# A change to a kernel

A Trainium2 kernel in raw Bass for eight cores. Each change is traced through the code before it is run; then its result is given, and at the end why.

## The inputs

The reference program's inputs, by name, type and shape, before any split over the cores:

~~~text
x: float32 [4, 512, 128]
ctx_768: float32 [4, 77, 96]
mask_BxS2_bk0: bool [4, 77]
mask_BxS2_bf1: bool [4, 77]
L0_attn_A_log: float32 [64]
L0_attn_WB: float32 [64, 128]
L0_attn_WC: float32 [128, 64]
L0_attn_D: float32 [128]
L0_attn_Wg: float32 [64, 128]
L0_attn_bg: float32 [64]
L0_attn_Wout: float32 [128, 128]
L0_attn_bout: float32 [128]
L0_attn_gamma: float32 [128]
L0_attn_beta: float32 [128]
L0_xattn_Wq: float32 [128, 128]
L0_xattn_Wk: float32 [96, 128]
L0_xattn_Wv: float32 [96, 128]
L0_xattn_Wo: float32 [128, 128]
L0_ffn_k0: bool [256, 512]
L0_ffn_k1: bool [512, 512]
L0_ffn_k2: bool [512, 128]
L0_ffn_s0: float32 []
L0_ffn_s1: float32 []
L0_ffn_s2: float32 []
L1_attn_Wk: float32 [128, 128]
L1_attn_bk: float32 [128]
L1_attn_Wv: float32 [128, 128]
L1_attn_bv: float32 [128]
L1_attn_ln_g: float32 [128]
L1_attn_ln_b: float32 [128]
L1_attn_Wo: float32 [128, 128]
L1_attn_bo: float32 [128]
L1_xattn_Wq: float32 [128, 1024]
L1_xattn_Wk: float32 [96, 1024]
L1_xattn_Wv: float32 [96, 1024]
L1_xattn_Wo: float32 [1024, 128]
L1_xattn_bo: float32 [128]
L1_ffn_w_router: float32 [128, 8]
L1_ffn_wi: float32 [8, 128, 512]
L1_ffn_wo: float32 [8, 512, 128]
L2_attn_ln1_w: float32 [128]
L2_attn_ln1_b: float32 [128]
L2_attn_q_w: float32 [128, 128]
L2_attn_q_b: float32 [128]
L2_attn_k_w: float32 [128, 128]
L2_attn_k_b: float32 [128]
L2_attn_v_w: float32 [128, 128]
L2_attn_v_b: float32 [128]
L2_attn_o_w: float32 [128, 128]
L2_attn_o_b: float32 [128]
L2_attn_ln2_w: float32 [128]
L2_attn_ln2_b: float32 [128]
L2_attn_fc_w: float32 [512, 128]
L2_attn_fc_b: float32 [512]
L2_attn_proj_w: float32 [128, 512]
L2_attn_proj_b: float32 [128]
L2_xattn_ln_x_g: float32 [96]
L2_xattn_ln_x_b: float32 [96]
L2_xattn_ln_l_g: float32 [128]
L2_xattn_ln_l_b: float32 [128]
L2_xattn_qn_g: float32 [64]
L2_xattn_kn_g: float32 [64]
L2_xattn_Wq: float32 [128, 128]
L2_xattn_Wkv: float32 [256, 96]
L2_xattn_Wlkv: float32 [256, 128]
L2_xattn_Wo: float32 [128, 128]
L2_xattn_bo: float32 [128]
L2_ffn_W1: float32 [8, 128, 512]
L2_ffn_b1: float32 [8, 512]
L2_ffn_W2: float32 [8, 512, 128]
L2_ffn_b2: float32 [8, 128]
L2_ffn_Wr: float32 [128, 8]
L2_ffn_br: float32 [8]
L3_attn_w_qkv: float32 [384, 128]
L3_attn_w_r1: float32 [128, 128]
L3_attn_b_r1: float32 [128]
L3_attn_w_r2: float32 [1, 128]
L3_attn_b_r2: float32 [1]
L3_attn_w_out: float32 [128, 128]
L3_attn_b_out: float32 [128]
L3_xattn_Wq: float32 [128, 128]
L3_xattn_Wk: float32 [96, 128]
L3_xattn_Wv: float32 [96, 128]
L3_xattn_Wo: float32 [128, 128]
L3_ffn_w_gate: float32 [512, 128]
L3_ffn_w_up: float32 [512, 128]
L3_ffn_w_down: float32 [128, 512]
~~~

## The kernel

This version passes the check below. Parts that the changes do not touch are left out, as marked.

~~~python
from contextlib import ExitStack
import concourse.bass as bass
from concourse import mybir
F32 = mybir.dt.float32
BF16 = mybir.dt.bfloat16
F32R = mybir.dt.float32r
U8 = mybir.dt.uint8
I32 = mybir.dt.int32
ALU = mybir.AluOpType
ACT = mybir.ActivationFunctionType
AX = mybir.AxisListType
CORES = 8
B, T, D = 4, 512, 128
P = 128
SIGNALS = 54
NT = T // P
# ... lines 17 to 23 left out
FC = FF // P
# ... lines 25 to 29 left out
ALL, SERVED = (REF, OWN, REF_MATE, OWN_MATE), (REF, OWN)
# ... lines 31 to 86 left out
        self.L = range(len(X))
        per = 8 // len(X)
        self.ps = [k.psum[:, per * j:per * (j + 1), :] for j in self.L]
class Net:
    def __init__(self, nc, stack, dram):
        self.nc, self.stack, self.dram = nc, stack, dram
        self.w, self.loaded, self.group = {}, {}, {}
        self.layer_no = 0
        for group, columns in WEIGHTS.items():
# ... lines 96 to 110 left out
        self.psum = stack.enter_context(nc.psum_tensor("psum", [P, 8, 512], F32))
# ... lines 112 to 122 left out
        self.ident16 = self.sb("ident_bf16", [P, P], BF16)
# ... lines 124 to 128 left out
        self.unseen = self.sb("unseen_bf16", [P, 4, P], BF16)
# ... lines 130 to 148 left out
    def sb(self, name, shape, dtype=F32):
        return self.stack.enter_context(self.nc.sbuf_tensor(name, shape, dtype))
    def sem(self, name):
        return self.stack.enter_context(self.nc.semaphore(name))
# ... lines 153 to 156 left out
        self.group[group] = tile
# ... lines 158 to 168 left out
        for group in groups:
# ... lines 170 to 174 left out
    def tmp(self, name, shape, dtype=F32):
        return self.layer.enter_context(self.nc.sbuf_tensor(f"{name}_{self.layer_no}", shape, dtype))
LN_SIGNALS = " ln_var ln_rs"
def variances(dve, c, S, src, st, n_rows, tiles, L, eps=None, first=None, twice=False):
# ... lines 179 to 208 left out
def normalise(dve, S, src, out, st, done, L, n_rows=P, tiles=NT, base=0):
    for j in L:
        dve.wait_ge(S["ln_rs"], base + j + 1)
# ... lines 212 to 215 left out
def vector_layernorm(dve, c, S, src, out, st, done, L, n_rows=P, tiles=NT, base=0, eps=None):
    variances(dve, c, S, src, st, n_rows, tiles, L, eps)
    normalise(dve, S, src, out, st, done, L, n_rows, tiles, base)
def pool_layernorm(k, pool, S, st, L, n_rows=P, tiles=NT, base=0):
    for j in L:
# ... lines 221 to 233 stand in the diff
        self.ready_from, self.tile_scale, self.y_at, self.turned = ready_from, tile_scale, y_at, turned
        self.in_sbuf, self.row, self.y_sb = in_sbuf, row, y_sb
        self.width = io.nt * P
        self.Y = ([v[:, 0:self.width].rearrange("p (t n) -> p t n", t=io.nt) for v in yT] if yT is not None else
                  [k.tmp(f"tail_y{j}", [P, io.nt, D])[:, :, :] for j in io.L])
    def add_bias(self, pool):
        for j in self.io.L:
            x = self.io.X[j][:, :, :]
            pool.tensor_tensor(x, x, rep(self.row, 1, self.io.nt), ALU.add).then_inc(self.S["tail_bias"], 1)
    def scalar(self, act):
        S, io = self.S, self.io
        if self.via is not None and not self.in_sbuf:
            for j in io.L:
                act.wait_ge(S[self.ready], self.ready_from + j + 1)
                act.activation(self.yT[j][:, 0:self.width], io.ps[j][:, self.via, 0:self.width], ACT.Identity,
                               bias=self.bias, scale=1.0).then_inc(S["tail_yT_sb"], 1)
        if self.turned:
            for j in io.L:
                act.wait_ge(S["tail_xT"], j + 1)
                if self.following is not None:
                    gain, shift = self.following[1:]
                    act.activation(io.XT[j], io.ps[j][:, self.bank_x, 0:self.width], ACT.Identity, bias=shift, scale=gain)
                else:
                    act.activation(io.XT[j], io.ps[j][:, self.bank_x, 0:self.width], ACT.Copy)
    def tensor(self, pe):
        k, S, io = self.k, self.S, self.io
        if self.via is not None:
            for j in io.L:
                pe.wait_ge(S["tail_yT_sb"], j + 1)
                for t in range(io.nt):
# ... lines 264 to 269 stand in the diff
                for t in range(io.nt):
                    x = io.X[j][:, t, :] if self.following is None else self.following[0][j][:, t, :]
                    ins = pe.transpose(io.ps[j][:, self.bank_x, t * P:(t + 1) * P], x, k.w["ident"])
                ins.then_inc(S["tail_xT"], 1)
    def vector(self, dve, c):
        S, io = self.S, self.io
        def add(j):
            name, each, before = self.y_at
            if self.y_sb is not None:
                dve.wait_ge(S[self.y_sb[j][1]], self.y_sb[j][2])
            else:
                dve.wait_ge(S[name], before + (j + 1) * each)
            if self.row is not None:
                dve.wait_ge(S["tail_bias"], j + 1)
            y = io.ps[j][:, self.bank, 0:self.width] if self.y_sb is None else self.y_sb[j][0]
# ... lines 285 to 307 left out
        for j in io.L:
            dve.wait_ge(S["ln_rs"], self.base + j + 1)
# ... lines 310 to 320 left out
        pool_layernorm(self.k, pool, self.S, self.st, self.io.L, tiles=self.io.nt, base=self.base)
# ... lines 322 to 326 left out
        self.k, self.S, self.st, self.io, self.y, self.xT = k, S, st, io, y, xT
# ... lines 328 to 344 left out
        S, io, st, Y = self.S, self.io, self.st[j], self.out
# ... lines 346 to 370 left out
        pool_layernorm(self.k, pool, self.S, self.st, [j], tiles=self.io.nt)
# ... lines 372 to 413 left out
    S = k.signals("filled above mixed x_in xT")
    io = k.lanes(ALL)
# ... lines 416 to 480 left out
class KeyTables:
    HG = 4
    GROUPS, WIDE, SC, LC = H // HG, HG * DH, HG * CTX, len(ALL) * CTX
    RUNS = -(-SC // P)
# ... lines 485 to 492 left out
        self.k, self.io, self.S, self.wk, self.wv = k, io, S, wk, wv
# ... lines 494 to 506 left out
        k, S = self.k, self.S
# ... lines 508 to 514 left out
    def copy_projected(self, act):
        k, S = self.k, self.S
        act.wait_ge(S["prep_k"], 1)
        act.activation(self.k_all[:, :], k.psum[:, 3, 0:self.LC], ACT.Copy).then_inc(S["prep_k_sb"], 1)
        act.wait_ge(S["prep_v"], 1)
        act.activation(self.V[:, :, :].rearrange("p j n -> p (j n)"), k.psum[0:CTX, 7, :], ACT.Copy).then_inc(S["prep_v_sb"], 1)
    def pick(self, pe):
        k, S = self.k, self.S
# ... lines 523 to 532 left out
    def copy_keys(self, act):
        for g in range(self.GROUPS):
            act.wait_ge(self.S["prep_picked"], g + 1)
            act.activation(self.keys[:, g, :], self.k.psum[:, 2 * g, 0:self.LC], ACT.Copy).then_inc(self.S["prep_keys"], 1)
    def place(self, pe, b):
        k, S = self.k, self.S
# ... lines 539 to 556 left out
        k, S = self.k, self.S
# ... lines 558 to 562 left out
        k, S = self.k, self.S
# ... lines 564 to 572 left out
        k, S, table = self.k, self.S, self.table
# ... lines 574 to 582 left out
        S = self.S
# ... lines 584 to 589 left out
        k, S, low = self.k, self.S, 64
# ... lines 591 to 604 left out
def l0_state_space(k, io, raw):
    nc, w = k.nc, k.w
    L, ps, X, XT = io.L, io.ps, io.X, io.XT
    S = k.signals("pre gate scanned hT_ps hT h_tok hn hnT_ps hnT y step"
                  + LN_SIGNALS + TAIL_SIGNALS + KeyTables.SIGNALS)
    with k.scratch():
        st = [k.tmp(f"stats{j}", [P, NT, 10]) for j in L]
# ... lines 612 to 615 left out
        gate = [k.tmp(f"gate{p}", [P, T]) for p in pairs]
        states = [k.tmp(f"states{p}", [P, T]) for p in pairs]
# ... lines 618 to 624 stand in the diff
            def _(sp):
                sp.wait_ge(k.contexts_loaded, 16 * (4 + 2 * 2 + 1))
            @block.tensor
            def _(pe):
# ... lines 629 to 641 left out
                for j in L:
                    pe.wait_ge(S["hT"], j + 1)
# ... lines 644 to 688 left out
            def _(dve):
# ... lines 690 to 703 left out
                for j in L:
                    dve.wait_ge(S["hT_ps"], j + 1)
                    dve.scalar_tensor_tensor(out=hT[j][:, :], in0=XT[j][:, :], scalar=D1[:, :],
                                             in1=ps[j][:, 0, :], op0=ALU.mult,
                                             op1=ALU.add).then_inc(S["hT"], 1)
# ... lines 709 to 726 left out
def two_sweep_attention(k, io, wq, wo, group):
    nc, w = k.nc, k.w
    L, X, XT, nt = io.L, io.X, io.XT, io.nt
    T = nt * P
# ... lines 731 to 733 left out
    RUNS = -(-SC // P)
# ... lines 735 to 740 left out
    UNITS = nt * GROUPS
# ... lines 742 to 744 left out
    last = len(L) - 1
    WEIGH_AT, TAKE_AT, BY_TOKEN_AT, DIVIDE_AT, TURN_AT, OUT_AT, PROJECT_AT = 2, 2, 3, 4, 5, 6, 7
    STEPS_AT, TURN_X_AT, X_AT = (8, 9, 10, 10, 12), 13, 14
    S = k.signals("kblock_pool q_in q_ps q_high q_low q_parts2 q_parts3 picked warm "
                  "no_parts scores max high nmax_parts turned nmaxT st exp "
                  "pv taken by_token inv attn attn_ps outT step" + LN_SIGNALS + END_SIGNALS)
    prep = k.prep
    table, keys, one_head, kblock, head_of, VA = prep.table, prep.keys, prep.one_head, prep.kblock, prep.head_of, prep.VA
    bank = lambda n: k.psum[:, n, :]
# ... lines 754 to 763 left out
    def ended(s, at):
        j, rest = divmod(s - at, PER)
        return j - 1 if rest == 0 and 1 <= j <= len(L) else None
# ... lines 767 to 769 left out
    with k.scratch():
        st = [k.tmp(f"stats{j}", [P, nt, 10]) for j in L]
# ... lines 772 to 786 left out
        with nc.Block(no_gpsimd_drain=True) as block:
# ... lines 788 to 799 left out
            def _(pe):
# ... lines 801 to 818 left out
                def maxima(j, u, n):
# ... lines 820 to 827 left out
                    if n < 2:
                        pe.wait_ge(S["q_low"], min(n, last) + 1)
# ... lines 830 to 834 left out
                def turn_maxima(j):
# ... lines 836 to 845 left out
                    ins.then_inc(S["turned"], 1)
                def scores_by_key(s):
# ... lines 848 to 854 left out
                    else:
                        pe.wait_ge(S["q_low"], min(2 + s, last) + 1)
# ... lines 857 to 923 left out
            def _(act):
# ... lines 925 to 939 left out
                for s in range(-LEAD, SLOTS + X_AT + 1):
                    j = turning(s, 2)
                    if j is not None:
                        act.wait_ge(S["turned"], j + 1)
# ... lines 944 to 958 left out
                    if j is not None:
# ... lines 960 to 962 left out
                        act.activation(weighed, k.psum[:, 4:6, 0:T], ACT.Copy).then_inc(S["taken"], 1)
# ... lines 964 to 1012 left out
            def _(pool):
# ... lines 1014 to 1027 left out
                for s in range(-LEAD, SLOTS + X_AT + 1):
                    j = turning(s, 0)
                    if j is not None:
                        pool.wait_ge(S["max"], UNITS * (j + 1))
                        if j >= 2:
                            pool.wait_ge(S["turned"], j - 1)
# ... lines 1034 to 1043 left out
def narrow_attention(k, io, wq, wk, wv, wo, group, mask=None):
# ... lines 1045 to 1047 left out
    L, X, XT, nt = io.L, io.X, io.XT, io.nt
    T = nt * P
# ... lines 1050 to 1056 left out
    RUNS = -(-SC // P)
# ... lines 1058 to 1062 left out
    S = k.signals("padded qT_ps qT masked scores max less exp sums inv norm pT_ps pT wv_ps outT y "
                  "yT step" + LN_SIGNALS + END_SIGNALS)
    bank = lambda n: k.psum[:, n, :]
# ... lines 1066 to 1072 left out
    def ended(s, r):
        j, rest = divmod(s - r, PER)
        return j - 1 if rest == 0 and 1 <= j <= len(L) else None
    Y_AT, YT_AT, TURN_Y_AT, STEPS_AT, TURN_X_AT, X_AT = 7, 8, 9, (10, 11, 12, 13, 15), 17, 18
    last = len(L) - 1
    y_bank = lambda j: bank(0 if j == last else 7)
    with k.scratch():
        st = [k.tmp(f"stats{j}", [P, nt, 10]) for j in L]
# ... lines 1081 to 1087 left out
        yT = k.tmp("yT", [P, T])
# ... lines 1089 to 1093 left out
        with nc.Block(no_gpsimd_drain=True) as block:
            @block.tensor
            def _(pe):
# ... lines 1097 to 1132 left out
                def project(j):
                    pe.wait_ge(S["outT"], j + 1)
                    if 1 <= j < last:
# ... lines 1136 to 1138 left out
                for s in range(-6, U + X_AT + 1):
# ... lines 1140 to 1145 left out
                        weigh(g)
                    if ended(s, Y_AT) is not None:
# ... lines 1148 to 1153 stand in the diff
            def _(act):
                for j in L:
                    act.wait_ge(S["qT_ps"], j + 1)
                    act.activation(qT[j][:, :], bank(4 + j)[:, 0:T], ACT.Copy, scale=float(DH) ** -0.5).then_inc(S["qT"], 1)
                for s in range(-3, U + X_AT + 1):
# ... lines 1159 to 1187 left out
                    if j is not None:
# ... lines 1189 to 1191 left out
                        act.activation(yT[:, :], y_bank(j)[:, 0:T], ACT.Copy).then_inc(S["yT"], 1)
# ... lines 1193 to 1244 left out
def l0_signs(k, io):
    nc, w = k.nc, k.w
    L, XT = io.L, io.XT
    PARTS = 2
    BANKS = 6
    S = k.signals("product high low low_x yT step" + LN_SIGNALS + END_SIGNALS)
    bank = lambda n: k.psum[:, n, :]
# ... lines 1252 to 1265 left out
    def ended(s, turns):
        kind, j, _ = item(s - turns)
        return j if kind == "y" else None
    TURN_Y_AT, STEPS_AT, ROOT_AT, X_AT = 1, (2, 3, 3, 4, 5), 4, 12
    def turned(s, later):
        for j in L:
            if s - later == place[("y", j, 0)] + (11 if j + 4 <= len(L) else 7):
                return j
    with k.scratch():
        st = [k.tmp(f"stats{j}", [P, NT, 10]) for j in L]
        parts = {"x": k.tmp("x_parts", [P, 2, PARTS, 1, T], F32R), "h1": k.tmp("h1_parts", [P, 2, PARTS, FC, T], F32R),
                 "h2": k.tmp("h2_parts", [P, 2, PARTS, FC, T], F32R)}
        yT = k.tmp("yT", [P, T])[:, :]
# ... lines 1279 to 1285 left out
        with nc.Block(no_gpsimd_drain=True) as block:
            @block.tensor
            def _(pe):
                k.have(pe, "const")
                def product(s):
# ... lines 1291 to 1304 left out
                    for c in range(chunks):
                        wait_for_parts(pe, before, j, c)
                        for a in range(PARTS):
# ... lines 1308 to 1317 stand in the diff
            def _(act):
                k.have(act, "vec")
                for s in range(N + X_AT + 1):
# ... lines 1321 to 1329 left out
                    if kind == "y":
# ... lines 1331 to 1333 left out
                        act.activation(yT, y_bank(j), ACT.Copy, scale=k.scale_size[:, 1:2]).then_inc(S["yT"], 1)
                    if turned(s, 1) is not None:
# ... lines 1336 to 1360 left out
    for group in AFTER_L0:
# ... lines 1362 to 1384 left out
class Fold:
    FIRST = (0, 5, 10, H)
    RUNS = -(-H * CTX // P)
# ... lines 1388 to 1403 left out
        self.vo_from = self.qk_from + H
# ... lines 1405 to 1440 left out
def l1_quaternion(k, io, fold):
    nc, w = k.nc, k.w
    L, ps, X, XT = io.L, io.ps, io.X, io.XT
    NQ = NT * D // 4
    S = k.signals("biases conjugated retrieved_dve kv_ps key_in val_in sq norm2 root normed folding folded zeros spaced bound memory n n_ps nT y "
                  "step pool_step" + LN_SIGNALS + TAIL_SIGNALS)
    last = len(L) - 1
    with k.scratch():
        st = [k.tmp(f"stats{j}", [P, NT, 10]) for j in L]
# ... lines 1450 to 1458 left out
        nT = [v[:, :, :].rearrange("p c n -> p (c n)") for v in sq]
# ... lines 1460 to 1466 stand in the diff
            return ap.rearrange("p t (c q) -> p t c q", c=4)
# ... lines 1468 to 1470 left out
        LATE = fold.GROUPS
        fold_bank = lambda n: ps[n % len(L)][:, 1, :]
        with nc.Block(no_gpsimd_drain=True) as block:
            @block.tensor
            def _(pe):
# ... lines 1476 to 1482 left out
                def folds(a, b):
                    for n in range(a, b):
# ... lines 1485 to 1487 left out
                        else:
# ... lines 1489 to 1494 stand in the diff
                    b = bound[j][:, :, :].rearrange("p c (t q) -> p c t q", t=NT)
# ... lines 1496 to 1503 left out
                folds(fold.vo_from, fold.vo_from + fold.GROUPS)
                memory_of(2)
# ... lines 1506 to 1511 stand in the diff
                        for t in range(NT):
# ... lines 1513 to 1523 left out
                folds(fold.chunks - LATE, fold.chunks)
                pe.wait_ge(S["folded"], fold.chunks)
                tail.tensor(pe)
            @block.scalar
            def _(act):
# ... lines 1529 to 1536 left out
                act.activation(fold.spaced_ctx, k.ctxT_all[:, :, :], ACT.Copy).then_inc(S["spaced"], 1)
                def keep(a, b):
                    for n in range(a, b):
                        act.wait_ge(S["folding"], n + 1)
                        fold.keep(act, n, fold_bank(n)).then_inc(S["folded"], 1)
# ... lines 1542 to 1610 left out
            def _(pool):
                c = Chain(pool, S["pool_step"])
                pool.memset(fold.spaced, 0.0).then_inc(S["zeros"], 1)
                k.have(pool, "rows")
                for a, row in enumerate((w["bk1"], w["bv1"])):
                    pool.tensor_copy(biases[:, a, :].rearrange("p (c q) -> p c q", c=4),
                                     row.rearrange("p (q c) -> p c q", c=4)).then_inc(S["biases"], 1)
# ... lines 1618 to 1621 left out
def wide_attention(k, io, fold):
    nc, w = k.nc, k.w
    L, X, XT, nt = io.L, io.X, io.XT, io.nt
    QK, VO, RUNS, FIRST, RUN, GROUPS = fold.QK, fold.VO, fold.RUNS, fold.FIRST, fold.RUN, fold.GROUPS
# ... lines 1626 to 1632 left out
    S = k.signals("padded scores max less exp sums inv norm pT_ps pT "
                  "used y yT step" + LN_SIGNALS + END_SIGNALS)
    bank = lambda n: k.psum[:, n, :]
# ... lines 1636 to 1641 left out
        before = u - PER
        return before + 1 if unit(u)[1] == GROUPS - 1 else before + nt + 1
    def ended(s, at):
        j, rest = divmod(s - at, PER)
        return j - 1 if rest == 0 and 1 <= j <= len(L) else None
# ... lines 1647 to 1650 left out
    with k.scratch():
        st = [k.tmp(f"stats{j}", [P, nt, 10]) for j in L]
# ... lines 1653 to 1657 left out
        yT = k.tmp("yT", [P, T])[:, :]
# ... lines 1659 to 1663 left out
        with nc.Block(no_gpsimd_drain=True) as block:
# ... lines 1665 to 1669 left out
            def _(pe):
# ... lines 1671 to 1690 left out
                def share(g, b):
                    j, hg = divmod(g, GROUPS)
                    i = RUN[hg] + b
                    last = RUNS - 1
# ... lines 1695 to 1699 left out
                    pe.matmul(bank(6 + j % 2), VO[j][0:rows, i * P:(i + 1) * P], pT[0:rows, g % 2, b, :],
                              start=(i == 0), stop=(i == last)).then_inc(S["y" if i == last else "used"], 1)
                pe.wait_ge(S["padded"], 1)
                for s in range(-6, U + 20):
# ... lines 1704 to 1708 left out
                    if 0 <= g < len(L) * GROUPS and b < runs_of[g % GROUPS]:
# ... lines 1710 to 1715 stand in the diff
            def _(act):
                act.activation(early[:, :], w["headmask"], ACT.Exp)
                k.have(act, "vec")
                for s in range(-3, U + 20):
# ... lines 1720 to 1745 left out
                    if j is not None:
# ... lines 1747 to 1749 left out
                        act.activation(yT, bank(6 + j % 2), ACT.Identity, bias=w["xbo1"],
                                       scale=1.0).then_inc(S["yT"], 1)
# ... lines 1752 to 1802 left out
def l1_mixture(k, io, served):
    nc, w = k.nc, k.w
    ps, X, XT, L = io.ps, io.X, io.XT, served.L
# ... lines 1806 to 1809 left out
    S = k.signals("logits less exp masks cum disp taken xin h_ps h eo_ps eo gates gd gd2 ct_ps ct y_tile step"
                  + LN_SIGNALS + TAIL_SIGNALS + TWICE_SIGNALS)
    bank = lambda n: k.psum[:, n, :]
    with k.scratch():
        st = [k.tmp(f"stats{j}", [P, NT, 12]) for j in L]
# ... lines 1815 to 1826 left out
        eo = room[0:CAP, 0:NL * E * D].rearrange("p (l e n) -> p l e n", l=NL, e=E)
# ... lines 1828 to 1834 stand in the diff
        with nc.Block(no_gpsimd_drain=True) as block:
            @block.tensor
            def _(pe):
                k.have(pe, "L1", "L1wi", "L1wo", "const")
                for j in io.L:
                    for t in range(NT):
                        at = (NT * j + t) * E
# ... lines 1842 to 1853 stand in the diff
                    for half in range(2):
# ... lines 1855 to 1888 left out
                for i in range(NB):
# ... lines 1890 to 1899 left out
                    ins.then_inc(S["y_tile"], 1)
                tail.tensor(pe)
            @block.scalar
            def _(act):
# ... lines 1904 to 1918 left out
                for e in range(E):
                    act.wait_ge(S["h_ps"], e + 1)
                    act.activation(hid[:, e, :, :].rearrange("p (a c) n -> p a (c n)", a=2),
                                   k.psum[:, 4 * (e % 2):4 * (e % 2) + 2, 0:2 * NL * CAP], ACT.Relu).then_inc(S["h"], 1)
                for i in range(NB):
                    act.wait_ge(S["ct_ps"], i + 1)
                    if i >= 2:
                        act.wait_ge(S["y_tile"], i - 1)
                    act.activation(ct[:, i % 2, :].rearrange("p (a n) -> p a n", a=2),
                                   k.psum[0:CAP, 4 * (i % 2):4 * (i % 2) + 2, :], ACT.Copy).then_inc(S["ct"], 1)
# ... lines 1929 to 2008 left out
class ExpertRows:
    def __init__(self, k, S):
        self.k, self.S = k, S
# ... lines 2012 to 2020 left out
    def scalar(self, act):
        k, S, w = self.k, self.S, self.k.w
# ... lines 2023 to 2034 left out
        act.activation(self.b1[:, :], k.psum[0:E * FC, 0, 0:P], ACT.Copy).then_inc(S["b1_turned"], 1)
        act.wait_ge(S["rest_ps"], 1)
        act.wait_ge(S["b2_sum"], 1)
        act.activation(self.rest[:, :], k.psum[:, 6, 0:E], ACT.Identity, bias=self.b2[:, :], scale=1.0).then_inc(S["rest"], 1)
        act.wait_ge(S["rows_ps"], 1)
        act.activation(self.rows[:, :].rearrange("p (b n) -> p b n", n=4 * P), k.psum[0:3, 4:6, :], ACT.Copy).then_inc(S["rows"], 1)
    def tensor(self, pe):
        k, S, w = self.k, self.S, self.k.w
        W2 = k.group["L2w2"]
        pe.transpose(k.psum[0:E * FC, 0, 0:P], w["b1"], w["ident"]).then_inc(S["b1_ps"], 1)
# ... lines 2045 to 2062 left out
        S, out, left = self.S, self.parts[:, :, :], self.left[:, :]
# ... lines 2064 to 2071 left out
def l2_linear_attention(k, io):
    nc, w = k.nc, k.w
    L, ps, X, XT = io.L, io.ps, io.X, io.XT
    VW = DH + 1
    SHARE = {"pool": (0, 7), "dve": (7, H)}
    S = k.signals("qkv_ps z expz qk vones q_in relu_b1 b2_sum others others_b1 b1_ps b1_turned rows_ps rows rest_ps rest rest_high rest_left rest_mid rest_parts kv_in kv_prod inner inner_pool attn a_ps aT x_ob o_tok x1 n2 n2_ps n2T fc_ps h "
                  "y step" + LN_SIGNALS + TAIL_SIGNALS + TWICE_SIGNALS + LastContext.SIGNALS)
    following = LastContext(k, S)
    with k.scratch():
        hT = [k.group["L1wi"][:, j * FC * T:(j + 1) * FC * T].rearrange("p (c n) -> p c n", c=FC) for j in L]
        st = [k.tmp(f"stats{j}", [P, NT, 12]) for j in L]
        xn = [k.tmp(f"xn{j}", [P, NT, D]) for j in L]
        xnT = [k.tmp(f"xnT{j}", [P, T]) for j in L]
        z = [k.tmp(f"z{j}", [P, NT, 2 * D]) for j in L]
        ez = [k.tmp(f"ez{j}", [P, NT, 2 * D]) for j in L]
        rz = [hT[j][:, 2:4, :].rearrange("p c n -> p (c n)").rearrange("p (t n) -> p t n", t=NT) for j in L]
# ... lines 2088 to 2091 left out
        o = [k.tmp(f"o{j}", [P, H, VW]) for j in L]
        rs = [k.psum[:, 1, j * H:(j + 1) * H] for j in L]
# ... lines 2094 to 2100 stand in the diff
            t, j = i // 2, i % 2
            a, b = SHARE[share]
# ... lines 2103 to 2107 left out
        following.scratch()
        with nc.Block(no_gpsimd_drain=True) as block:
            @block.sync
            def _(sp):
                for group in ("L2w1", "L2w2"):
                    sp.dma_start(k.group[group][:, :], k.dram[group]).then_inc(k.loaded[group], 16)
                table.sync(sp)
                sp.wait_ge(k.b1_written, 16)
# ... lines 2116 to 2121 stand in the diff
                                        start=True, stop=True)
                    ins.then_inc(S["qkv_ps"], 1)
                pe.wait_ge(S["qk"], 2)
# ... lines 2125 to 2130 stand in the diff
                        ins = pe.transpose(ps[j][:, 0, t * P:(t + 1) * P], attn[j][:, t, :], w["ident"])
                    ins.then_inc(S["a_ps"], 1)
                for j in L:
                    pe.wait_ge(S["aT"], j + 1)
                    for t in range(NT):
# ... lines 2136 to 2141 stand in the diff
                        ins = pe.transpose(ps[j][:, 0, t * P:(t + 1) * P], xn[j][:, t, :], w["ident"])
                    ins.then_inc(S["n2_ps"], 1)
                for f in range(FC):
                    for j in L:
# ... lines 2146 to 2148 left out
                        pe.matmul(ps[j][:, f % 2, :], w["fc"][:, f * P:(f + 1) * P], xnT[j][:, :],
                                  start=True, stop=True).then_inc(S["fc_ps"], 1)
                for j in L:
                    pe.wait_ge(S["h"], 2 * (FC - 1) + j + 1)
                    for t in range(NT):
                        for f in range(FC):
                            ins = pe.matmul(ps[j][:, 2, t * P:(t + 1) * P], hT[j][:, f, t * P:(t + 1) * P],
                                            w["proj"][:, f * P:(f + 1) * P], start=(f == 0), stop=(f == FC - 1))
                    ins.then_inc(S["y"], 1)
                tail.tensor(pe)
            @block.scalar
            def _(act):
# ... lines 2161 to 2171 left out
                for j in L:
                    act.wait_ge(S["a_ps"], j + 1)
                    act.activation(xnT[j][:, :], ps[j][:, 0, :], ACT.Copy).then_inc(S["aT"], 1)
# ... lines 2175 to 2270 left out
class LastContext:
# ... lines 2272 to 2274 left out
    RUNS = -(-HG * CTX // P)
    SIGNALS = " last_zeros last_mover last_kT last_values last_placed_ps last_placed"
    def __init__(self, k, S):
        self.k, self.S = k, S
# ... lines 2279 to 2283 left out
        self.before = self.HG * CTX - CTX
# ... lines 2285 to 2289 left out
    def scalar_keys(self, act):
        k, S = self.k, self.S
# ... lines 2292 to 2294 left out
        act.activation(self.V[:, :], k.psum[0:CTX, 2, P:2 * P], ACT.Copy).then_inc(S["last_values"], 1)
        for h in range(H):
            act.activation(self.kblock[:, h, :], k.psum[:, 2, 0:CTX], ACT.Copy, scale=k.w["headmask"][:, h:h + 1])
    def scalar_values(self, act):
        act.wait_ge(self.S["last_placed_ps"], 1)
        act.activation(self.VA[:, :, :, :, :].rearrange("p b g j n -> p (b g j n)"),
                       self.k.psum[:, 5, 0:self.RUNS * P], ACT.Copy).then_inc(self.S["last_placed"], 1)
    def tensor_keys(self, pe):
        k, S, w = self.k, self.S, self.k.w
        context = k.ctxT[OWN]
        k.have(pe, "ctxw")
        pe.matmul(k.psum[:, 2, 0:CTX], w["xk3"], context, start=True, stop=True).then_inc(S["last_kT"], 1)
        pe.matmul(k.psum[0:CTX, 2, P:2 * P], context, w["xv3"], start=True, stop=True).then_inc(S["last_kT"], 1)
    def tensor_values(self, pe):
        k, S = self.k, self.S
# ... lines 2310 to 2318 left out
class SortedRows:
    TOKENS = 2 * T
    TILES = (TOKENS + E * (P - 1)) // P
    ROW = D + 4
# ... lines 2323 to 2327 left out
def l2_perceiver(k, io):
    nc, w = k.nc, k.w
    L, ps, X, XT = io.L, io.ps, io.X, io.XT
    KEYS = T + CTX
    UNITS = 2 * NT * 2
    S = k.signals("zeros cn cn_ps cnT ckv_ps ckv qkv_ps v sq rms root inv_c c_rms qk ck q_ps q_sb k_sb scl mask scores max "
                  "exp pT_ps pT pTc pv attn a_ps aT y blank step" + LN_SIGNALS + TAIL_SIGNALS)
    with k.scratch():
        st = [k.tmp(f"stats{j}", [P, NT, 10]) for j in L]
# ... lines 2337 to 2339 left out
        xn = [k.tmp(f"xn{j}", [P, NT, D]) for j in L]
        xnT = [k.tmp(f"xnT{j}", [P, T]) for j in L]
# ... lines 2342 to 2355 left out
        nmax = [k.tmp(f"nmax{j}", [P, 2]) for j in L]
        rs = [k.tmp(f"rs{j}", [P, 2]) for j in L]
# ... lines 2358 to 2364 stand in the diff
        def unit(n):
# ... lines 2366 to 2371 left out
        with nc.Block(no_gpsimd_drain=True) as block:
# ... lines 2373 to 2376 left out
                sp.dma_start(sorted_zero.dram.rearrange("(t p) n -> p t n", p=P), sorted_zero.rows).then_inc(k.zeros_written, 16)
# ... lines 2378 to 2383 stand in the diff
                        pe.matmul(ps[j][:, t // 2, (t % 2) * 2 * D:(t % 2 + 1) * 2 * D], x, w["xqkv2"][:, 0:2 * D],
# ... lines 2385 to 2576 left out
            def _(pool):
# ... lines 2578 to 2586 left out
                pool.iota(sorted_zero.ids, [[P, SortedRows.TILES]], base=SortedRows.TOKENS, channel_multiplier=1).then_inc(S["blank"], 1)
                tail.gpsimd(pool)
def l2_switch(k, io, ternary):
    nc, w = k.nc, k.w
    L, ps, X, XT = io.L, io.ps, io.X, io.XT
    NB = len(L) * NT
    TILES, ROW = SortedRows.TILES, SortedRows.ROW
# ... lines 2594 to 2598 left out
    S = k.signals("k128 absum total mean logits less exp onehot count slots map iota x_high x_low onto "
                  "x0 x1 x2 x3 x_rows ids xT_ps xT h_ps h hT_ps hT y_ps y_in y_sb fetched0 fetched1 fetched2 x_ps "
                  "half slots_x slots_ps step" + LN_SIGNALS)
    S["placed"] = k.sem("switch_placed")
    S["scattered"] = k.sem("switch_scattered")
    UNITS = ((1, 0, NT // 2), (1, NT // 2, NT), (0, 0, NT))
    bank = lambda n: k.psum[:, n, :]
# ... lines 2606 to 2610 left out
    with k.scratch():
        st = k.tmp("stats", [P, RING, 10])
# ... lines 2613 to 2630 left out
        with nc.Block(no_gpsimd_drain=True) as block:
            @block.sync
            def _(sp):
# ... lines 2634 to 2637 left out
                sp.wait_ge(S["scattered"], 16 * TILES)
# ... lines 2639 to 2643 left out
            def _(pe):
                k.have(pe, "L2", "L2w1", "L2w2", "const")
                for j in L:
                    for t in range(NT):
# ... lines 2648 to 2653 stand in the diff
                    pe.matmul(bank(2)[:, 0:E], k.ones16[:, :], onehot[:, b, :], start=(b == 0), stop=(b == NB - 1))
                for b in range(NB - 1):
                    pe.matmul(bank(1)[:, (b + 1) * E:NB * E].rearrange("p (b e) -> p b e", e=E), k.ones16[:, :],
# ... lines 2657 to 2662 stand in the diff
                    skip_runtime_bounds_check_because="a count of at most 8 expert ends, clamped to 7 by VectorE")
                pe.wait_ge(S["x_high"], 2)
# ... lines 2665 to 2689 left out
                def turn_h(n):
                    pe.wait_ge(S["h"], n + 1)
                    if n >= 2:
                        pe.wait_ge(S["hT"], n - 1)
# ... lines 2694 to 2696 left out
                def down(n):
                    e = chosen[n]
                    pe.wait_ge(S["hT"], n + 1)
# ... lines 2700 to 2702 left out
                    for f in range(FC):
                        pe.matmul(out, hT[:, n % 2, f * P:(f + 1) * P], W2[:, bass.ds(e * FF + f * D, D)],
# ... lines 2705 to 2709 left out
                for n in range(TILES + 2):
                    if n % GROUP == 2 and 2 <= n // GROUP + 1 < LOADS:
                        turn_x(n // GROUP + 1)
                    if n < TILES:
# ... lines 2714 to 2717 left out
                    if 0 <= n - 1 < TILES:
                        turn_h(n - 1)
                    if 0 <= n - 2:
# ... lines 2721 to 2726 stand in the diff
                        ins = pe.transpose(bank(u)[:, t * P:(t + 1) * P], X[j][:, t, :], w["ident"])
                    ins.then_inc(S["x_ps"], 1)
# ... lines 2729 to 2733 left out
            def _(act):
# ... lines 2735 to 2740 left out
                def copy_x(g):
                    many = len(in_load(g)) * P
# ... lines 2743 to 2746 left out
                for n in range(1, TILES + 1):
# ... lines 2748 to 2752 left out
                    act.activation(hT[:, (n - 1) % 2, :], bank(2 + (n - 1) % 2), ACT.Relu).then_inc(S["hT"], 1)
# ... lines 2754 to 2759 left out
            def _(dve):
# ... lines 2761 to 2805 left out
                for n in range(TILES + 4):
# ... lines 2807 to 2812 left out
                    if n % 2 == 0 and n >= 4:
                        dve.wait_ge(S["ln_rs"], pair_of(n - 4) + 1)
                        for m in (n - 5, n - 4):
                            if m >= 0:
                                dve.tensor_scalar(ys[:, m, :], y[:, ring(m), :], st[:, ring(m), 6:7], st[:, ring(m), 9:10],
                                                  ALU.subtract, ALU.mult).then_inc(S["y_sb"], 1)
# ... lines 2819 to 2857 left out
            def _(pool):
# ... lines 2859 to 2862 left out
                pool.iota(x_rows[:, :, D].bitcast(I32), [[P, NB]], base=0, channel_multiplier=1).then_inc(S["ids"], 1)
# ... lines 2864 to 2872 left out
                def scatter(n):
                    if n % GROUP == 0:
                        pool.wait_ge(S[f"x{n // GROUP}"], 16)
                    pool.wait_ge(S["y_sb"], n + 1)
# ... lines 2877 to 2886 left out
def l3_attention(k, io):
    nc, w = k.nc, k.w
    ps, L = io.ps, io.L
    XTR, XTO = k.XT[REF], k.XT[OWN]
    XTS = k.XTslots[:, :, :].rearrange("p s n -> p (s n)")
    SN = 2
# ... lines 2893 to 2896 left out
    KEY_TILES = [range(SLOT_TILES[1][0] + 1), range(SLOT_TILES[0][1] + 1)]
    TILES = [(s, b) for s in range(SN) for b in KEY_TILES[s]]
    UNSEEN = {(0, 0): 0, (0, 1): 1, (1, 2): 2, (1, 3): 3}
    UNITS = [(g, s, b) for g in range(GROUPS) for s, b in TILES]
# ... lines 2901 to 2904 left out
    S = k.signals("q_ps k_ps zeros pick v_ps v_ones v blk blk_ps blk_k r1 h1 r2 keep rows kf kr km ksplit qf qk qh qr qm"
                  " qsplit picked in_act in_dve s1 part_max nmax nmax_parts nmax_ps nmaxT s2 exp pv outT o_ps attn"
                  " a_ps aT y step astep" + LN_SIGNALS + TAIL_SIGNALS)
# ... lines 2908 to 2922 left out
    with k.scratch():
        st = [k.tmp(f"stats{s}", [P, 1, 10]) for s in range(SN)]
# ... lines 2925 to 2944 left out
        yT = [k.tmp(f"yT{s}", [P, P]) for s in range(SN)]
        tail = Tail(k, S, st, io, via=1, ready="y", bias=w["b_out"], yT=yT)
# ... lines 2947 to 3250 left out
def l3_bitnet(k, io, ternary):
    nc, w = k.nc, k.w
    L, ps, X, XT, NT, T = io.L, io.ps, io.X, io.XT, io.nt, io.nt * P
    S = k.signals("unround quant x_ps xqT gu_ps silu hid hscale hq hq_ps hqT y_tile step"
                  + LN_SIGNALS + TAIL_SIGNALS)
    UNITS = 2 * NT
    with k.scratch():
        st = [k.tmp(f"stats{j}", [P, NT, 10]) for j in L]
# ... lines 3259 to 3270 left out
        tail = Tail(k, S, st, io, turned=False, y_at=("y_tile", 1, UNITS - 2), tile_scale=sd)
        with nc.Block(no_gpsimd_drain=True) as block:
            @block.tensor
            def _(pe):
# ... lines 3275 to 3297 left out
                def down(n):
# ... lines 3299 to 3303 left out
                    ins.then_inc(S["y_tile"], 1)
# ... lines 3305 to 3313 left out
            def _(act):
# ... lines 3315 to 3321 left out
                for n in range(UNITS + 1):
# ... lines 3323 to 3327 left out
                    if n >= 1:
                        j, t = (n - 1) % 2, (n - 1) // 2
                        act.wait_ge(S["hq_ps"], n)
                        if n - 1 >= 2:
                            act.wait_ge(S["y_tile"], n - 2)
# ... lines 3333 to 3382 left out
def build(nc, dram):
    with ExitStack() as stack:
        k = Net(nc, stack, dram)
        w = k.w
        four, served, slots = k.lanes(ALL), k.lanes(SERVED), k.slots()
# ... lines 3388 to 3393 left out
        with ExitStack() as across:
            fold = Fold(k, across, len(ALL))
# ... lines 3396 to 3407 left out
def layout(i):
# ... lines 3409 to 3464 left out
    row, col = np.arange(P)[:, None], np.arange(P)[None, :]
# ... lines 3466 to 3498 left out
    for core in range(CORES):
# ... lines 3500 to 3523 left out
    for core in range(CORES):
# ... lines 3525 to 3528 left out
~~~

## The check

Each version is built for the chip and then run in the instruction-level simulator with its race detector on. The run must end, and the outputs must be finite and agree with the reference within bounds. A version can fail by a data race, a semaphore race, a deadlock, NaN or inf, wrong values, a read of memory that it has not written, or a refusal by the build. The simulator fills memory that was never written with NaN and refuses most reads of bytes that still belong to an earlier tile. The race detector takes semaphore waits and drains, with what follows from them, as order. Queue order serves between TensorE's matmuls and transposes, except in the row-tile case below; on another engine it does not order a compute instruction's write after an earlier compute instruction's read, whatever the distance. It also counts as data races, when nothing orders them, two engines on one PSUM bank and 32-partition quadrant, reads included; two matmuls from different row tiles of one tiling mode into one bank and quadrant; and two Pool instructions in which different Q7 cores both read or both write the same 16 partitions, the cores being counted from each operand's start partition. A wait on an engine's compute instruction covers its earlier compute instructions. Most reads of SBUF or PSUM bytes last written under another tensor's name are refused, padding included.

## Change 1, to the kernel above

~~~diff
--- before.py
+++ after.py
@@ -221,13 +221,17 @@
         pool.wait_ge(S["ln_var"], base + j + 1)
         pool.tensor_tensor(st[j][0:n_rows, 0:tiles, 9], st[j][0:n_rows, 0:tiles, 8],
                            k.half[0:n_rows, 0:tiles], ALU.pow).then_inc(S["ln_rs"], 1)
+def idle_products(k, pe, bank, many):
+    for _ in range(many):
+        pe.matmul(k.psum[:, bank, :], k.ident16[:, :], k.unseen[:, :, :].rearrange("p a n -> p (a n)"), start=True, stop=True)
 TWICE_SIGNALS = " tail_var2 tail_rs2 tail_xn tail_xn_ps"
 TAIL_SIGNALS = " tail_bias tail_yT_sb tail_y tail_x tail_xT"
 class Tail:
     def __init__(self, k, S, st, io, base=0, via=None, ready=None, bias=None, bank=3, yT=None,
                  bank_x=2, x_factor=1.0, y_scale=None, y_at=("tail_y", 1, 0), tile_scale=None, ready_from=0,
-                 turned=True, in_sbuf=False, row=None, y_sb=None, following=None):
+                 turned=True, in_sbuf=False, row=None, y_sb=None, idle=None, following=None):
         self.following = following
+        self.idle = idle
         self.k, self.S, self.st, self.io, self.base, self.via = k, S, st, io, base, via
         self.ready, self.bias, self.bank, self.yT = ready, bias, bank, yT
         self.bank_x, self.x_factor, self.y_scale = bank_x, x_factor, y_scale
@@ -264,6 +268,8 @@
                     ins = pe.transpose(io.ps[j][:, self.bank, t * P:(t + 1) * P],
                                        self.yT[j][:, t * P:(t + 1) * P], k.w["ident"])
                 ins.then_inc(S["tail_y"], 1)
+        if self.idle is not None:
+            idle_products(k, pe, self.idle, 16)
         if self.turned:
             for j in io.L:
                 pe.wait_ge(S["tail_x" if self.following is None else "tail_xn"], j + 1)
@@ -618,7 +624,7 @@
         hT = [k.tmp(f"hT{j}", [P, T]) for j in L]
         hn = [k.tmp(f"hn{j}", [P, NT, D]) for j in L]
         hnT = [k.tmp(f"hnT{j}", [P, T]) for j in L]
-        tail = Tail(k, S, st, io, base=len(L), bank=1, bank_x=0, y_at=("y", 1, 0), row=w["bout_row"])
+        tail = Tail(k, S, st, io, base=len(L), bank=1, bank_x=0, y_at=("y", 1, 0), row=w["bout_row"], idle=6)
         prep = KeyTables(k, io, S, w["k0"], w["v0"])
         with nc.Block(no_gpsimd_drain=True) as block:
             @block.sync
@@ -1148,6 +1154,8 @@
                         project(ended(s, Y_AT))
                     if ended(s, TURN_Y_AT) is not None:
                         end.turn_y(pe, ended(s, TURN_Y_AT), yT[:, :], "yT")
+                    if ended(s, TURN_X_AT) == last:
+                        idle_products(k, pe, 3, 12)
                     if ended(s, TURN_X_AT) is not None:
                         end.turn_x(pe, ended(s, TURN_X_AT))
             @block.scalar
@@ -1308,10 +1316,13 @@
                             ins = pe.matmul(out, weights[:, c, f * P:(f + 1) * P], parts[before][:, j % 2, a, c, :],
                                             start=(c == 0 and a == 0), stop=(c == chunks - 1 and a == PARTS - 1))
                     ins.then_inc(S["product"], 1)
+                idle_products(k, pe, 5, 9)
                 for s in range(N + X_AT + 1):
                     product(s)
                     if ended(s, TURN_Y_AT) is not None:
                         end.turn_y(pe, ended(s, TURN_Y_AT), yT, "yT")
+                    if turned(s, 0) == L[-1]:
+                        idle_products(k, pe, 0, 12)
                     if turned(s, 0) is not None:
                         end.turn_x(pe, turned(s, 0))
             @block.scalar
@@ -1460,7 +1471,7 @@
         normed = [v[:, :, :].rearrange("p c n -> p (c n)") for v in key]
         yT = [v[:, :, :].rearrange("p c n -> p (c n)") for v in val]
         half_bias = w["bo1_row"]
-        tail = Tail(k, S, st, io, base=len(L), bank=0, bank_x=1, y_at=("y", 1, 0), row=half_bias, yT=yT, x_factor=2.0)
+        tail = Tail(k, S, st, io, base=len(L), bank=0, bank_x=1, y_at=("y", 1, 0), row=half_bias, yT=yT, x_factor=2.0, idle=7)
         def tiles(ap):
             return ap.rearrange("p c (t q) -> p t c q", t=NT)
         def in_order(ap):
@@ -1489,6 +1500,8 @@
                             pe.wait_ge(S["folded"], n - len(L) + 1)
                         fold.product(pe, n, fold_bank(n)).then_inc(S["folding"], 1)
                 folds(0, fold.vo_from)
+                pe.wait_ge(S["folded"], fold.vo_from)
+                idle_products(k, pe, 7, 36)
                 def memory_of(j):
                     pe.wait_ge(S["bound"], j + 1)
                     pe.matmul(ps[j][:, 0, :], w["tri"], bound[j][:, :, :].rearrange("p c n -> p (c n)"), start=True, stop=False)
@@ -1506,6 +1519,7 @@
                 memory_of(3)
                 folds(fold.vo_from + fold.GROUPS, fold.chunks - LATE)
                 pe.wait_ge(S["folded"], fold.chunks - LATE)
+                idle_products(k, pe, 7, 16)
                 for i in range(len(L) + 1):
                     if i < len(L):
                         pe.wait_ge(S["n"], i + 1)
@@ -1710,6 +1724,8 @@
                         share(g, b)
                     if ended(s, 6) is not None:
                         end.turn_y(pe, ended(s, 6), yT, "yT")
+                    if ended(s, 14) == len(L) - 1:
+                        idle_products(k, pe, 0, 14)
                     if ended(s, 14) is not None:
                         end.turn_x(pe, ended(s, 14))
             @block.scalar
@@ -1828,7 +1844,7 @@
         ct = room[0:CAP, NL * E * D:NL * E * D + 2 * E * P].rearrange("p (a n) -> p a n", a=2)
         xn = [k.tmp(f"xn{j}", [P, NT, D]) for j in L]
         k.by_place = k.group["L1"][:, 3 * T:3 * T + 6 * D].rearrange("p (a n) -> p a n", a=2)
-        tail = Tail(k, S, st, served, following=(xn, w["ln1_w"], w["ln1_b"]), y_at=("y_tile", NT, 0), yT=[k.group["L2w2"][:, j * T:(j + 1) * T] for j in L])
+        tail = Tail(k, S, st, served, following=(xn, w["ln1_w"], w["ln1_b"]), idle=6, y_at=("y_tile", NT, 0), yT=[k.group["L2w2"][:, j * T:(j + 1) * T] for j in L])
         wi = w["wi"].rearrange("p (e f) -> p e f", e=E)
         wo = w["wo"].rearrange("p (e c n) -> p e c n", e=E, c=FC)
         late = [w["late_ref"], w["late_own"]]
@@ -1842,12 +1858,14 @@
                         ins = pe.matmul(bank(2)[:, at:at + E], XT[j][:, t * P:(t + 1) * P], w["router1"],
                                         start=True, stop=True)
                 ins.then_inc(S["logits"], 1)
+                idle_products(k, pe, 0, 18)
                 pe.wait_ge(S["masks"], 1)
                 flat = mask16[:, :, :, :].rearrange("p a b e -> p (a b e)")
                 pe.matmul(bank(6)[:, 0:2 * NBR * E], k.ones16[:, :], flat, start=True, stop=True)
                 served16 = mask16[:, :, 0:NB, :].rearrange("p a b e -> p a (b e)")
                 pe.matmul(bank(6)[:, 2 * NBR * E:2 * NBR * E + 2 * NB * E].rearrange("p (a n) -> p a n", a=2),
                           k.tri16[:, :], served16, start=True, stop=True).then_inc(S["cum"], 1)
+                idle_products(k, pe, 1, 16)
                 for i in range(NB):
                     j, t = i // NT, i % NT
                     pe.wait_ge(S["disp"], i + 1)
@@ -2094,7 +2112,7 @@
         queries = [ps[j][:, 3, :].rearrange("p (t n) -> p t n", t=NT) for j in L]
         attn = [k.tmp(f"attn{j}", [P, NT, D]) for j in L]
         z2 = [z[j][:, :, 0:D] for j in L]
-        tail = Tail(k, S, st, io, base=2, following=(z2, w["ln_l_g"], w["ln_l_b"]), bank=2, y_at=("y", 1, 0), row=w["proj_b_row"], yT=xnT)
+        tail = Tail(k, S, st, io, base=2, following=(z2, w["ln_l_g"], w["ln_l_b"]), bank=2, y_at=("y", 1, 0), row=w["proj_b_row"], yT=xnT, idle=5)
         weights, biases = k.by_place[:, 0, :], k.by_place[:, 1, :]
         x_ob = [hT[j][:, 0, :].rearrange("p (t n) -> p t n", t=NT) for j in L]
         def queries_by_sums(eng, i, share):
@@ -2116,6 +2134,7 @@
             @block.tensor
             def _(pe):
                 k.have(pe, "L2", "const")
+                idle_products(k, pe, 7, 18)
                 for j in L:
                     for t in range(NT):
                         ins = pe.matmul(ps[j][:, t, 0:3 * D], XT[j][:, t * P:(t + 1) * P], weights[:, :],
@@ -2125,6 +2144,7 @@
                 following.tensor_keys(pe)
                 table.tensor(pe)
                 following.tensor_values(pe)
+                idle_products(k, pe, 7, 24)
                 for j in L:
                     pe.wait_ge(S["attn"], (NT - 1) * 2 + j + 1)
                     for t in range(NT):
@@ -2136,6 +2156,7 @@
                         ins = pe.matmul(ps[j][:, 2, t * P:(t + 1) * P], xnT[j][:, t * P:(t + 1) * P], w["o2"],
                                         start=True, stop=True)
                     ins.then_inc(S["o_tok"], 1)
+                idle_products(k, pe, 7, 16)
                 for j in L:
                     pe.wait_ge(S["n2"], j + 1)
                     for t in range(NT):
@@ -2358,7 +2379,7 @@
         pT = [k.group["L1"][:, T + j * T:T + (j + 1) * T] for j in L]
         sorted_zero = SortedRows(k)
         pTc = [k.tmp(f"pTc{j}", [CTX, P]) for j in L]
-        tail = Tail(k, S, st, io, base=2, bank=1, y_at=("y", 1, 0), row=w["xbo2_row"], yT=xnT)
+        tail = Tail(k, S, st, io, base=2, bank=1, y_at=("y", 1, 0), row=w["xbo2_row"], yT=xnT, idle=6)
         TURN, WEIGH, DIVIDE = 2, 3, 4
         def both(j):
             return ps[j][:, 0:2, :].rearrange("p b (t n) -> p (b t) n", t=2)
@@ -2378,6 +2399,7 @@
             @block.tensor
             def _(pe):
                 k.have(pe, "L2", "ctxw", "const")
+                idle_products(k, pe, 7, 18)
                 def project(j):
                     for t in range(NT):
                         x = XT[j][:, t * P:(t + 1) * P]
@@ -2648,6 +2670,7 @@
                         ins = pe.matmul(ps[j][:, 0, t * E:(t + 1) * E], XT[j][:, t * P:(t + 1) * P],
                                         w["router2"], start=True, stop=True)
                     ins.then_inc(S["logits"], 1)
+                idle_products(k, pe, 3, 10)
                 pe.wait_ge(S["onehot"], 1)
                 pe.matmul(bank(1)[:, 0:E], k.tri16[:, :], onehot[:, 0, :], start=True, stop=True)
                 for b in range(NB):
@@ -2657,6 +2680,7 @@
                               rep(onehot[:, b, :], 1, NB - 1 - b), start=(b == 0), stop=False)
                 pe.matmul(bank(1)[:, E:NB * E], k.tri16[:, :], onehot[:, 1:NB, :].rearrange("p b e -> p (b e)"),
                           start=False, stop=True).then_inc(S["count"], 1)
+                idle_products(k, pe, 3, 8)
                 pe.wait_ge(S["map"], 1)
                 _, chosen = nc.values_load_multi_w_load_instructions(
                     expert_of[0:1, :], engines=[mybir.EngineType.PE], min_val=0, max_val=E - 1,
@@ -2721,6 +2745,8 @@
                         down(n - 2)
                     if n == GROUP - 1:
                         turn_x(1)
+                pe.wait_ge(S["hT"], TILES)
+                idle_products(k, pe, 3, 36)
                 for u, (j, a, b) in enumerate(UNITS):
                     pe.wait_ge(S[f"fetched{u}"], 16)
                     for t in range(a, b):
~~~

### Trace

1. Hunks in order.
 - `idle_products`: `many` matmuls, `k.ident16` by `k.unseen` (bf16), into the whole of one PSUM bank. `Tail` gains `idle`.
 - `Tail.tensor`: 16 such products before the `tail_x`/`tail_xn` waits.
 - `l0_state_space`: tail idle bank 6.
 - `narrow_attention`: bank 3, 12 times, before the last `turn_x`.
 - `l0_signs`: bank 5, 9 times at the start; bank 0, 12 times before the last `turn_x`.
 - `l1_quaternion`: bank 7 in the tail; a new wait `folded >= fold.vo_from` with 36 products; 16 more after `chunks - LATE`.
 - `wide_attention`: bank 0, 14 times.
 - `l1_mixture`: tail bank 6; bank 0, 18 times; bank 1, 16 times.
 - `l2_linear_attention`: tail bank 5; bank 7, 18, 24 and 16 times.
 - `l2_perceiver`: tail bank 6; bank 7, 18 times.
 - `l2_switch`: bank 3, 10, 8 and 36 times, with a new wait `hT >= TILES`.

2. Operand legality. `ident16` is [128,128] bf16, and `unseen` is [128,4,128], rearranged to [128,512]. The output `k.psum[:, bank, :]` is 512 fp32, exactly one 2 KiB bank. `start=True, stop=True` overwrites 128 partitions and clears the bank's bits in all four quadrants. This is legal. The lines that fill `unseen` and `ident16` are left out, so their order before the first read cannot be closed from the print.

3. Bank numbers. `per = 8 // len(X)`: with four lanes `ps[j]` is banks 2j and 2j+1; with two lanes it is banks 4j to 4j+3. Any idle bank must hold nothing live and must have no ScalarE or VectorE access unordered with the products. The Trainium skill's PSUM page says a TensorE write against an engine's read on one bank and quadrant is a collision, at any address.

4. `l0_state_space`, bank 6 = `ps[3][:, 0]`. VectorE reads it in `in1=ps[j][:, 0, :]` and increments `hT`; TensorE waits `hT >= j + 1` for j up to 3. `copy_keys` reads bank `2 * g`, which may include 6, and the wait on `prep_keys` is not printed. The tail's DVE operand is bank 1 of each lane (1, 3, 5, 7), so it does not meet bank 6. Nothing printed fails.

5. `narrow_attention`, bank 3, at s = len(L)·PER + 17. `qT` used bank 4 + j of each lane j, and `y_bank` is 0 for the last lane, else 7. The bank users of scores and of `end` are left out, so it stays open without a finding.

6. `l0_signs`. The nine products into bank 5 stand before any product of the block, so no consumer in it has a result to read yet. The 12 into bank 0 come at `place[y,3] + 7`, six steps after the last `turn_y`. Which banks `end` uses is left out.

7. `l1_quaternion`. `fold_bank(n)` gives banks 1, 3, 5, 7. With `folded >= fold.vo_from`, every earlier fold bank has been read by `keep`, so bank 7 is drained when the 36 start. Can the new wait deadlock? The loop already needed `folded` up to `vo_from - 4`; the new wait needs all of them. Where ScalarE splits its `keep` calls is left out. The later 16 follow `folded >= chunks - LATE`, and the tail's 16 follow `folded >= chunks`. The tail's y is in bank 0 of each lane (0, 2, 4, 6), so bank 7 is not read as y.

8. `wide_attention`, bank 0. y uses banks 6 and 7. The last unit ended 14 steps earlier. The bank into which `turn_y` writes is left out.

9. `l1_mixture`. Logits go to bank 2, so bank 0 holds nothing at the first 18. Cum is in bank 6, so the 16 into bank 1 do not touch it. `h_ps` and `ct_ps` use 0, 1, 4, 5 later on the same TensorE queue. The tail's bank 6 is lane 1's `bank_x`; its y is in banks 3 and 7. Cum's read must precede `disp`, which TensorE waits on. No fault is seen.

10. `l2_linear_attention`, first 18 into bank 7. With two lanes bank 7 is `ps[1][:, 3]`, later written by the qkv matmul of j = 1, t = 3. TensorE writes land in issue order by the TensorE page, and the reader waits `qkv_ps`. This closes.

11. The 24 into bank 7, between `following.tensor_values(pe)` and `pe.wait_ge(S["attn"], (NT - 1) * 2 + j + 1)`. Is bank 7 empty there? The layer declares `queries = [ps[j][:, 3, :].rearrange("p (t n) -> p t n", t=NT) for j in L]`. For j = 1 that is bank 7, all 512 columns: four tiles of 128 query values.
 - It is not the raw projection, which lies in bank t, columns 0 to 383, per tile. So it is a table filled after qkv was consumed.
 - It sits beside `queries_by_sums(eng, i, share)`, whose `SHARE` gives heads 0 to 6 to Pool and 7 to H to VectorE. Pool cannot touch PSUM, so VectorE is the natural reader. The SBUF page explains the benefit: a VectorE instruction with two SBUF inputs contends with Pool reads.
 - With i from 0 to 7, i = 1, 3, 5, 7 take j = 1. The last, i = 7, leads to `attn` = 8.

12. What orders those 24 products after the readers? TensorE has waited `qk >= 2` and whatever `table.tensor` and the two `following` calls wait on. Names among them (`b1_turned`, `rows`, `last_values`) concern weights and context. The wait that covers the eight units, `attn` of 7 and 8, stands after the products. So while VectorE reads `queries[1]`, TensorE overwrites all of bank 7. The printed PSUM uses of that span also keep off banks 3 and 7: `ExpertRows` uses 0, 4, 5, 6, `LastContext` uses 2 and 5, and `rs` uses bank 1. This fits those two banks being live. The lines inside `queries_by_sums` are left out, so the reader is inferred, not printed.

13. The remaining products of that layer. The 16 into bank 7 follow waits on `attn` and `aT`, so the queries are spent. The tail's bank 5 = `ps[1][:, 1]` follows the waits on `h` up to the last f, which cover the reads of `fc_ps`. Both close.

14. `l2_perceiver`. The 18 into bank 7 stand at the block's start. The tail's bank 6 is lane 1's `bank_x`, and its y is in banks 1 and 5. No clash is seen.

15. `l2_switch`. Logits are in banks 0 and 4, counts in 1 and 2, so bank 3 is free for the 10 and the 8. `hT_ps` alternates banks 2 and 3, read by `bank(2 + (n - 1) % 2)`. The new wait `hT >= TILES` covers its last read, and `down(TILES - 1)` had already waited for that value, so there is no new deadlock.

16. Weighing. The one place where printed lines put live data under an idle bank is `queries[1]` in bank 7 during the 24 products. The only printed wait that covers its readers comes too late. A race detector would meet an unordered TensorE write against VectorE access on that bank before any wrong value is compared. The unseen bank choices and the unseen fold split are weaker risks. A data race is forecast, with doubt because the body of `queries_by_sums` is not printed.

Verdict before the run: it fails with a data race (chance of passing: 33 in 100).

### Result

The version failed with a data race.

~~~text
PsumBankConflict: PSUM bank conflict (core 0): PE WRITE(psum) and the earlier DVE READ(psum) both use PSUM bank 7, partitions 0-31, and nothing orders them: the earlier instruction is DVE instruction #943 and engine PE is only synchronized with DVE instructions through #931.
Prior Instruction I-5684 : DVE TensorTensor wait:S[step0_20]>=6 out=[dt.float32@inner1_8_set+504:[[1152, 128], [1, 648]]] in=[dt.float32@psum_set+3896:[[4096, 128], [8, 9], [0, 9], [1, 8]], dt.float32@kv1_8_set:[[72, 128], [0, 9], [1, 72]]] op=AluOpType.mult  update:S[step0_22]++1
Current Instruction I-5372 :  PE Matmult out=[dt.float32@psum_set+3584:[[4096, 128], [1, 512]]] in=[dt.bfloat16@unseen_bf16_set:[[512, 128], [1, 512]], dt.bfloat16@ident_bf16_set:[[128, 128], [1, 128]]] start_tensor_calc=True stop_tensor_calc=True tile_size=(128, 128) tile_position=(0, 0) 
~~~

## Trying a fix

Steps 11 and 12 found it. Offset 3896 is bank 7 (from 3584), column 312: tile 2, likely head 7, so unit 5. DVE #943 lies past PE's #931. A repair needs a spent bank: `rows` reads bank 4 before `tensor_values` likely refills bank 5.

~~~diff
--- before.py
+++ after.py
@@ -2145,5 +2145,5 @@
                 table.tensor(pe)
                 following.tensor_values(pe)
-                idle_products(k, pe, 7, 24)
+                idle_products(k, pe, 4, 24)
                 for j in L:
                     pe.wait_ge(S["attn"], (NT - 1) * 2 + j + 1)
~~~

Bank 4 is off both query banks and the `rs` bank. Its printed reader, the copy of banks 4 and 5 that signals `rows`, must precede the placement in bank 5, and the next printed writer is the `attn` transpose on the same queue. Nothing is allocated and no count moves. The risks are an access to bank 4 in a left-out line and a second conflict at another idle bank; they leave moderate doubt. Chance of passing: 80 in 100.

The patched version passed the check.

The run confirms that the patched version passes with all 24 products in place; it was not run on a chip. The patch cures the fault: the products leave `queries[1]` alone, with no added wait and nothing of the change given up. That bank 4 is spent there was argued partly from left-out lines, likely ones by the try's own word. The run supports it but does not show which wait orders it. No other printed place needs mending.

## Why change 1 failed

The rule that decides is on the Trainium skill's PSUM page: TensorE and VectorE accesses to one bank and quadrant need an order between them, at whatever address. Before the change, no printed TensorE write touched bank 7 between the qkv products and the `attn` waits. The change puts 24 writes there, and no wait before them covers all of VectorE's reads of `queries[1]`.

A chip could be harmed too (not run): that page says that accesses colliding in time mostly give readers wrong data and end the run with status 1004. Products landing before a read also overwrite live queries.

The trace in hindsight. Steps 11 and 12 decided the case, and their conclusion holds. The reader in step 12 was inferred because the body of `queries_by_sums` is left out; the message settles that it is a VectorE instruction.

Steps 2, 4, 5, 6 and 8 rested partly on left-out lines: who fills `unseen` and `ident16`, and which banks `end` and the key tables use. The patched version keeps all those additions and passes, so the check finds no fault there. Step 7's unseen `keep` split likewise causes no deadlock in that version.

To carry over. When filler matmuls are added to a PSUM bank, list every view of that bank, such as `queries`. Then check that each read or write of it by another engine is ordered before or after the filler, and that the filler overwrites nothing still to be read.
